# A change to a kernel

A Trainium2 kernel in raw Bass. Each change is traced through the code before it is run; then its result is given, and at the end why.

## The inputs

From the reference program:

~~~python
kernel_name = 'mk_sandwich_d1_jaxref_r4_5d108b'
~~~

The reference program's inputs, by name, type and shape:

~~~text
L0_attn_x: float32 [8, 2048, 256]
L0_attn_time_decay: float32 [256]
L0_attn_time_first: float32 [256]
L0_attn_time_mix_k: float32 [1, 1, 256]
L0_attn_time_mix_v: float32 [1, 1, 256]
L0_attn_time_mix_r: float32 [1, 1, 256]
L0_attn_Wk: float32 [256, 256]
L0_attn_Wv: float32 [256, 256]
L0_attn_Wr: float32 [256, 256]
L0_attn_Wo: float32 [256, 256]
L0_ffn_router_w: float32 [256, 8]
L0_ffn_w1: float32 [8, 256, 256]
L0_ffn_w2: float32 [8, 256, 256]
L0_ffn_shared_gate_up: float32 [256, 512]
L0_ffn_shared_down: float32 [256, 256]
L0_ffn_shared_gate_w: float32 [256, 1]
~~~

## The kernel

This version passes the check below. Parts that the changes do not touch are left out, as marked.

~~~python
from contextlib import ExitStack
import concourse.bass as bass
from concourse import mybir
ALU = mybir.AluOpType
ACT = mybir.ActivationFunctionType
AX_X = mybir.AxisListType.X
F32 = mybir.dt.float32
F32R = mybir.dt.float32r
U32 = mybir.dt.uint32
P = 128
# ... lines 11 to 30 stand in the diff
    def index(self):
        return self.base + self.off
def rwkv_moe(nc, x, decay, u_in, mix_k, mix_v, mix_r, wkT, wvT, wrT, woT, router, w1, w2,
             gate_up, down, gate_w, out):
    B, T, D = x.shape
    E = w1.shape[0]
    H = D // P
    NCH = B * T // TC
    assert D == 256 and E == 8 and T == CARRY * TC and NCH % CARRY == 0
    SLOTS = E + 1
    RW = E + 2
    x_v = x.rearrange("b (c j p) d -> (b c) p j d", j=NT, p=P)
    out_v = out.rearrange("b (c j p) d -> (b c) p j d", j=NT, p=P)
    with ExitStack() as ctx:
        def sb(name, shape, dt=F32):
            return ctx.enter_context(nc.sbuf_tensor(name, shape, dt))
# ... lines 47 to 55 stand in the diff
        mxh = sb("mxh", [P, H, TC], F32R)
        mxl = sb("mxl", [P, H, TC], F32R)
        kk = sb("kk", [P, H, TC])
        vv = sb("vv", [P, H, TC])
        tr = sb("tr", [P, H, TC])
        st = sb("st", [P, 3, H, TC + 1])
        be = sb("be", [P, H, TC])
        ee = sb("ee", [P, H, TC])
        x1 = sb("x1", [P, 2, NT, D])
        h2h = sb("h2h", [P, H, TC], F32R)
        h2l = sb("h2l", [P, H, TC], F32R)
        hf = sb("hf", [P, 2, TC])
        hh = sb("hh", [P, 2, 2, TC], F32R)
        hl = sb("hl", [P, 2, 2, TC], F32R)
        acc = sb("acc", [P, NT, D])
        fin = sb("fin", [P, NT, D])
# ... lines 72 to 83 stand in the diff
        mv = sb("mv", [P, 4, NT, 2])
        var = sb("var", [P, 4, NT])
        rstd = sb("rstd", [P, 4, NT])
        lg = sb("lg", [P, NT, RW])
# ... lines 88 to 90 left out
        ex = sb("ex", [P, NT, E])
        pw = sb("pw", [P, NT, E])
# ... lines 93 to 97 left out
        PA = [ctx.enter_context(nc.psum_tensor(f"PA{i}", [P, TC], F32)) for i in range(4)]
        Z = [ctx.enter_context(nc.psum_tensor(f"Z{i}", [P, TC], F32)) for i in range(2)]
        Y = [ctx.enter_context(nc.psum_tensor(f"Y{i}", [P, TC], F32)) for i in range(2)]
        nrm_r = nrm[:, :].rearrange("p (j d) -> p j d", j=NT)
        nrm_c = nrm[:, :].rearrange("p (a t) -> p a t", a=H)
        def view(t, piece, off, n):
            a = piece * PIECE + off
            return t[:, a:a + H * n].rearrange("p (a n) -> p a n", a=H)
        def both(piece, off, n):
            return view(wh, piece, off, n), view(wl, piece, off, n)
        Wk, Wv, Wr, Wo = (both(i // 2, (i % 2) * H * D, D) for i in range(4))
        W1 = [both(2 + e // 2, (e % 2) * H * D, D) for e in range(E)]
        W2 = [both(6 + e // 2, (e % 2) * H * D, D) for e in range(E)]
        Wg = both(10, 0, 2 * D)
        Wd = both(11, 0, D)
        MH = (mxh, mxl)
        stage = [kk, vv, tr, be]
        def src_mat(m):
            return m.rearrange("(a p) n -> p a n", p=P)
        loads = [[(0, src_mat(wkT)), (H * D, src_mat(wvT))], [(0, src_mat(wrT)), (H * D, src_mat(woT))]]
        for w in (w1, w2):
            for e in range(0, E, 2):
                loads.append([(0, src_mat(w[e])), (H * D, src_mat(w[e + 1]))])
        loads.append([(0, src_mat(gate_up))])
        loads.append([(0, src_mat(down))])
        s_const = sem("s_const")
        s_held = [sem("s_held_pool"), sem("s_held_dve")]
        s_vec = sem("s_vec")
        s_prep = sem("s_prep")
        s_aprep = sem("s_aprep")
# ... lines 128 to 134 stand in the diff
        s_nx = sem("s_nx")
        s_T1 = sem("s_T1")
        s_hT = sem("s_hT")
        s_dif = sem("s_dif")
        s_mix = sem("s_mix")
        s_mxh = sem("s_mxh")
        s_mxl = sem("s_mxl")
        s_proj = sem("s_proj")
# ... lines 143 to 149 left out
        s_lag = sem("s_lag")
        s_E = sem("s_E")
        s_bv = sem("s_bv")
        s_scan = sem("s_scan")
        s_ev = sem("s_ev")
        s_num = sem("s_num")
        s_den = sem("s_den")
        s_rec = sem("s_rec")
# ... lines 158 to 161 left out
        s_O = sem("s_O")
        s_on = sem("s_on")
        s_x1 = sem("s_x1")
        s_h2 = sem("s_h2")
        s_T2 = sem("s_T2")
        s_h2h = sem("s_h2h")
        s_h2l = sem("s_h2l")
        s_rt = sem("s_rt")
        s_lg = sem("s_lg")
        s_route = sem("s_route")
        s_pw = sem("s_pw")
# ... lines 173 to 179 left out
        s_acc = sem("s_acc")
        s_fin = sem("s_fin")
        s_fo = sem("s_fo")
# ... lines 183 to 189 stand in the diff
                for q in range(CARRY):
                    body(Chunk(i * CARRY, 2 + q), Chunk(i * CARRY, 1 + q))
# ... lines 192 to 197 stand in the diff
            with nc.allow_non_contiguous_dma(reason="small vectors, once"):
                for i, v in enumerate((mix_k, mix_v, mix_r)):
                    sp.dma_start(vec[:, i, :], v.rearrange("o t (a p) -> p (o t a)", p=P)).then_inc(s_vec, 16)
                for i, v in enumerate((u_in, decay)):
                    sp.dma_start(vec[:, 3 + i, :], v.rearrange("(a p) -> p a", p=P)).then_inc(s_vec, 16)
                sp.wait_ge(s_const, 3)
                sp.dma_start(rwf[:, :, 0:E], src_mat(router)).then_inc(s_vec, 16)
                sp.dma_start(rwf[:, :, E:E + 1], src_mat(gate_w)).then_inc(s_vec, 16)
            for n, parts in enumerate(loads):
                if n >= 4:
                    sp.wait_ge(s_wh, n - 3)
                    sp.wait_ge(s_wl, n - 3)
                for off, src in parts:
# ... lines 211 to 229 stand in the diff
            nc.gpsimd.memset(ident[:, :], 0.0).then_inc(s_const, 1)
            pool.wait_ge(s_const, 1)
# ... lines 232 to 282 stand in the diff
                pool.wait_ge(s_x1, m.nth(1, 1))
# ... lines 284 to 294 stand in the diff
            act.wait_ge(s_vec, 16 * 7)
            nc.scalar.activation(negw[:, :], vec[:, 4, :], ACT.Exp).then_inc(s_aprep, 1)
            copy(rwh[:, :, :], rwf[:, :, :]).then_inc(s_aprep, 1)
            filled = [0] * 4
            for n, parts in enumerate(loads):
                filled[n % 4] += 16 * len(parts)
                act.wait_ge(s_wld[n % 4], filled[n % 4])
# ... lines 302 to 309 stand in the diff
                    act.wait_ge(s_mix, c.back(1).nth(6, 6))
                start = c.off % CARRY == 0
                if start:
                    copy(hT[:, :, 0], zero[:, :]).then_inc(s_hT, 1)
                else:
                    copy(hT[:, :, 0], hT[:, :, TC]).then_inc(s_hT, 1)
                act.wait_ge(s_hT, c.nth(3, 1))
                for a in range(H):
                    act.wait_ge(s_T1, c.nth(2, a + 1))
                    copy(hT[:, a, 1:TC + 1], PA[a][:, :]).then_inc(s_hT, 1)
            def mix_high(c, i):
                act.wait_ge(s_mix, c.nth(6, 2 * i + 2))
                if i:
                    act.wait_ge(s_proj, c.nth(6, 2 * i))
                elif c.has(1):
                    act.wait_ge(s_O, c.back(1).nth(2, 2))
                copy(mxh[:, :, :], nrm_c).then_inc(s_mxh, 1)
            def evacuate(c, i):
                if c.has(1):
                    act.wait_ge(s_gt, c.back(1).nth(1, 1))
                for a in range(H):
                    act.wait_ge(s_proj, c.nth(6, 2 * i + a + 1))
                    src = PA[(2 + 2 * i + a) % 4]
                    if i < 2:
                        copy((kk, vv)[i][:, a, :], src[:, :]).then_inc(s_kvr, 1)
                    else:
                        nc.scalar.activation(tr[:, a, :], src[:, :], ACT.Tanh, scale=0.5).then_inc(s_kvr, 1)
            def exps(c):
                act.wait_ge(s_kP, c.nth(1, 1))
                nc.scalar.activation(be[:, :, :], be[:, :, :], ACT.Exp).then_inc(s_be, 1)
                act.wait_ge(s_dP, c.nth(1, 1))
# ... lines 341 to 347 stand in the diff
            def rw_high(c):
                act.wait_ge(s_rw, c.nth(1, 1))
                act.wait_ge(s_proj, c.nth(6, 6))
                copy(mxh[:, :, :], nrm_c).then_inc(s_rwh, 1)
            def h2_high(c):
                for a in range(H):
# ... lines 354 to 360 stand in the diff
                    act.wait_ge(s_z, m.nth(2 * (E + 2), 2 * s + f + 1))
                    if s:
                        act.wait_ge(s_hl, m.nth(2 * SLOTS, 2 * (s - 1) + f + 1))
                    elif m.has(1):
                        act.wait_ge(s_hl, m.back(1).nth(2 * SLOTS, 2 * E + f + 1))
                    nc.scalar.activation(hf[:, f, :], Z[f][:, :], ACT.Silu).then_inc(s_hs, 1)
                    if s < E:
                        high(m, s, f)
            def high(m, s, f):
# ... lines 370 to 375 left out
                elif m.has(1):
                    act.wait_ge(s_y, m.back(1).nth(2 * SLOTS, 2 * (SLOTS - 1 - s % 2) + 2))
                copy(hh[:, s % 2, f, :], hf[:, f, :]).then_inc(s_hh, 1)
            def body(c, m):
                def part(s):
# ... lines 381 to 390 stand in the diff
                part(3)
                evacuate(c, 1)
# ... lines 393 to 395 left out
                part(5)
                part(6)
# ... lines 398 to 421 stand in the diff
                w = sum(H * src.shape[2] for _, src in parts)
# ... lines 423 to 431 stand in the diff
                dve.wait_ge(s_bst[n], c.nth(NT, NT))
                dve.sem_inc(s_held[1], 1)
                for j in range(NT):
                    V.bn_aggr(mv[:, n, j, :], bst[:, n, j, :]).then_inc(s_mv[n], 1)
            def normed(n, c, out_tile, tile, done):
                dve.wait_ge(s_rstd[n], c.nth(2, 2))
# ... lines 438 to 461 stand in the diff
                    dve.wait_ge(s_den, c.back(1).nth(1, 1))
                    dve.wait_ge(s_num, c.back(1).nth(1, 1))
                if start:
                    V.memset(st[:, 0, :, 0:1], -1e30).then_inc(s_carry, 1)
                    V.memset(st[:, 1:3, :, 0:1], 0.0).then_inc(s_carry, 1)
                else:
                    V.tensor_copy(st[:, 0, :, 0:1], st[:, 0, :, TC:TC + 1]).then_inc(s_carry, 1)
                    V.tensor_copy(st[:, 1:3, :, 0:1], st[:, 1:3, :, TC:TC + 1]).then_inc(s_carry, 1)
                dve.wait_ge(s_carry, c.nth(2, 2))
                for a in range(H):
                    dve.wait_ge(s_kvr, c.nth(6, a + 1))
                    V.tensor_tensor_scan(st[:, 0, a, 1:TC + 1], negw[:, a:a + 1].to_broadcast([P, TC]),
                                         kk[:, a, :], st[:, 0, a, 0:1], ALU.add, ALU.max).then_inc(s_P, 1)
                dve.wait_ge(s_P, c.nth(2, 2))
                V.tensor_tensor(be[:, :, :], kk[:, :, :], st[:, 0, :, 1:TC + 1], ALU.subtract).then_inc(s_kP, 1)
# ... lines 477 to 483 stand in the diff
                    V.tensor_tensor_scan(st[:, 1, a, 1:TC + 1], dif[:, a, :], be[:, a, :], st[:, 1, a, 0:1],
                                         ALU.mult, ALU.add).then_inc(s_scan, 1)
                dve.wait_ge(s_bv, c.nth(1, 1))
                for a in range(H):
# ... lines 488 to 527 stand in the diff
                    step[0] += 1
# ... lines 529 to 537 stand in the diff
                    last = V.max(top[:, j, :], lg[:, j, 0:E])
                done(last)
                after(1)
                done(V.tensor_tensor(ex[:, :, :], lg[:, :, 0:E], top[:, :, 0:1].to_broadcast([P, NT, E]),
                                     ALU.subtract))
                for j in range(NT):
                    last = V.max_index(idx[:, j, :], top[:, j, :], lg[:, j, 0:E])
                done(last)
                after(3)
                done(V.tensor_copy(idf[:, :, :], idx[:, :, :]))
                after(4)
                V.tensor_tensor(m1[:, :, :], iota8[:, :, :], idf[:, :, 0:1].to_broadcast([P, NT, E]), ALU.is_equal)
                done(V.tensor_tensor(m2[:, :, :], iota8[:, :, :], idf[:, :, 1:2].to_broadcast([P, NT, E]),
                                     ALU.is_equal))
                after(5)
                done(V.tensor_tensor(m1[:, :, :], m1[:, :, :], m2[:, :, :], ALU.add))
                dve.wait_ge(s_pw, c.nth(1, 1))
                done(V.tensor_reduce(ssum[:, :], pw[:, :, :], AX_X, ALU.add))
                after(7)
                V.reciprocal(ssum[:, :], ssum[:, :])
                done(V.tensor_tensor(m2[:, :, :], m1[:, :, :], pw[:, :, :], ALU.mult))
                after(8)
                done(V.tensor_tensor(cw[:, :, 0:E], m2[:, :, :],
                                     ssum[:, :].unsqueeze(2).to_broadcast([P, NT, E]), ALU.mult))
                dve.wait_ge(s_sg, c.nth(1, 1))
                done(V.tensor_scalar(cw[:, :, E], sgt[:, :], 0.5, 0.5, ALU.mult, ALU.add))
                assert step[0] == NROUTE
            def low(m, s):
                for f in range(2):
                    dve.wait_ge(s_hh, m.nth(2 * SLOTS, 2 * s + f + 1))
                    V.tensor_tensor(hl[:, s % 2, f, :], hf[:, f, :], hh[:, s % 2, f, :].bitcast(F32),
                                    ALU.subtract).then_inc(s_hl, 1)
            def shared_hidden(m):
                for f in range(2):
                    dve.wait_ge(s_hs, m.nth(2 * SLOTS, 2 * E + f + 1))
                    dve.wait_ge(s_z, m.nth(2 * (E + 2), 2 * (E + 1) + f + 1))
                    V.tensor_tensor(hf[:, f, :], hf[:, f, :], Z[f][:, :], ALU.mult).then_inc(s_hu, 1)
            def gather(m, s):
                if s == 0:
                    dve.wait_ge(s_route, m.nth(NROUTE, NROUTE))
                    if m.has(1):
                        dve.wait_ge(s_fin, m.back(1).nth(NT, NT))
                for j in range(NT):
                    if j % 2 == 0:
                        dve.wait_ge(s_y, m.nth(2 * SLOTS, 2 * s + j // 2 + 1))
                    y = Y[j // 2][:, (j % 2) * D:(j % 2 + 1) * D]
                    if s == 0:
                        V.tensor_scalar(acc[:, j, :], y, cw[:, j, 0:1], None, ALU.mult).then_inc(s_acc, 1)
                    else:
                        dve.wait_ge(s_acc, m.nth(NT * SLOTS, NT * (s - 1) + j + 1))
                        V.scalar_tensor_tensor(out=acc[:, j, :], in0=y, scalar=cw[:, j, s:s + 1],
                                               in1=acc[:, j, :], op0=ALU.mult, op1=ALU.add).then_inc(s_acc, 1)
            def final(m):
                dve.wait_ge(s_acc, m.nth(NT * SLOTS, NT * SLOTS))
                stats(3, m, lambda j: acc[:, j, :])
                if m.has(1):
                    dve.wait_ge(s_out, m.back(1).nth(16, 16))
                normed(3, m, lambda j: fin[:, j, :], lambda j: acc[:, j, :], s_fin)
            def body(c, m):
# ... lines 597 to 647 stand in the diff
            def product(out_ap, terms, first=True, last=True):
                todo = []
                for (lh, ll), (rh, rl) in terms:
                    todo += [(lh, rh), (lh, rl), (ll, rh)]
# ... lines 652 to 668 stand in the diff
                if i == 0:
                    if c.has(1):
# ... lines 671 to 676 stand in the diff
                for e in range(H):
                    product(PA[(2 + 2 * i + e) % 4][:, :],
                            [((W[0][:, a, e * P:(e + 1) * P], W[1][:, a, e * P:(e + 1) * P]),
                              (mxh[:, a, :], mxl[:, a, :])) for a in range(H)]).then_inc(s_proj, 1)
            def out_product(c):
# ... lines 682 to 684 left out
                for j in range(NT):
                    ins = product(PA[j // 2][:, (j % 2) * D:(j % 2 + 1) * D],
                                  [((mxh[:, a, j * P:(j + 1) * P], mxl[:, a, j * P:(j + 1) * P]),
                                    (Wo[0][:, a, :], Wo[1][:, a, :])) for a in range(H)])
                    if j % 2:
                        ins.then_inc(s_O, 1)
# ... lines 691 to 700 stand in the diff
                                    (rwh[:, a, :], rwl[:, a, :])) for a in range(H)])
                ins.then_inc(s_rt, 1)
            def hidden(m, s):
                W, off = (W1[s], 0) if s < E else (Wg, (s - E) * D)
                if s == 0:
                    pe.wait_ge(s_h2l, m.nth(2, 2))
                for f in range(2):
                    if s:
                        pe.wait_ge(s_hs, m.nth(2 * SLOTS, 2 * (s - 1) + f + 1))
                    elif m.has(1):
                        pe.wait_ge(s_hu, m.back(1).nth(2, f + 1))
                    cols = slice(off + f * P, off + (f + 1) * P)
                    product(Z[f][:, :], [((W[0][:, a, cols], W[1][:, a, cols]), (h2h[:, a, :], h2l[:, a, :]))
                                         for a in range(H)]).then_inc(s_z, 1)
            def outputs(m, s):
                W = W2[s] if s < E else Wd
                pe.wait_ge(s_hl, m.nth(2 * SLOTS, 2 * s + 2))
                for j in range(NT):
                    if j % 2 == 0:
                        if s:
                            pe.wait_ge(s_acc, m.nth(NT * SLOTS, NT * (s - 1) + j + 2))
                        elif m.has(1):
                            pe.wait_ge(s_acc, m.back(1).nth(NT * SLOTS, NT * E + j + 2))
                    ins = product(Y[j // 2][:, (j % 2) * D:(j % 2 + 1) * D],
                                  [((hh[:, s % 2, f, j * P:(j + 1) * P], hl[:, s % 2, f, j * P:(j + 1) * P]),
# ... lines 726 to 760 stand in the diff
                router_product(c)
            def tail(m):
                for s in range(E + 2):
                    hidden(m, s)
# ... lines 765 to 771 stand in the diff
_FFN = ["L0_ffn_router_w", "L0_ffn_w1", "L0_ffn_w2", "L0_ffn_shared_gate_up", "L0_ffn_shared_down",
        "L0_ffn_shared_gate_w"]
# ... lines 774 to 790 left out
~~~

## The check

Each version is built for the chip and then run in the instruction-level simulator with its race detector on. The run must end, and the outputs must be finite and agree with the reference within bounds. A version can fail by a data race, a semaphore race, a deadlock, NaN or inf, wrong values, a read of memory that it has not written, or a refusal by the build. The simulator fills memory that was never written with NaN and refuses most reads of bytes that still belong to an earlier tile. The race detector takes semaphore waits and drains, with what follows from them, as order. Queue order serves between TensorE's matmuls and transposes, except in the row-tile case below; on another engine it does not order a compute instruction's write after an earlier compute instruction's read, whatever the distance. It also counts as data races, when nothing orders them, two engines on one PSUM bank and 32-partition quadrant, reads included; two matmuls from different row tiles of one tiling mode into one bank and quadrant; and two Pool instructions in which different Q7 cores both read or both write the same 16 partitions, the cores being counted from each operand's start partition. A wait on an engine's compute instruction covers its earlier compute instructions. Most reads of SBUF or PSUM bytes last written under another tensor's name are refused, padding included.

## Change 1, to the kernel above

~~~diff
--- before.py
+++ after.py
@@ -11,20 +11,20 @@
 TC = 512
 NT = TC // P
 EPS = 1e-5
-EMAX = 40.0
+EBOUND = 2.0 ** 57
 PIECE = 1024
 CARRY = 4
-EULER = 2.718281828459045
 class Chunk:
     def __init__(self, base, off):
         self.base, self.off = base, off
     def nth(self, per, k):
         return self.base * per + (self.off * per + k)
+    def pair(self, per, k):
+        return self.base * (per // 2) + (self.off // 2 * per + k)
+    def ahead(self, n):
+        return Chunk(self.base, self.off + n)
     def back(self, n):
         return Chunk(self.base, self.off - n)
-    @property
-    def first(self):
-        return not isinstance(self.base, int) or self.off > 0
     def has(self, n):
         return not isinstance(self.base, int) or self.off >= n
     @property
@@ -47,9 +47,10 @@
         def sem(name):
             return ctx.enter_context(nc.semaphore(name))
         WP = 12
-        wh = sb("wh", [P, WP * PIECE], F32R)
-        wl = sb("wl", [P, WP * PIECE], F32R)
-        xin = sb("xin", [P, NT, D])
+        wh = sb("wh", [P, WP * PIECE - H * D], F32R)
+        wl = sb("wl", [P, WP * PIECE - H * D], F32R)
+        xin = sb("xin", [P, 2, NT, D])
+        nx = sb("nx", [P, NT, D])
         nrm = sb("nrm", [P, NT * D])
         hT = sb("hT", [P, H, TC + 1])
         dif = sb("dif", [P, H, TC])
@@ -72,12 +73,10 @@
         ident = sb("ident", [P, P])
         vec = sb("vec", [P, 5, H])
         negw = sb("negw", [P, H])
-        lim = sb("lim", [P, H])
         rwf = sb("rwf", [P, H, RW])
         rwh = sb("rwh", [P, H, RW], F32R)
         rwl = sb("rwl", [P, H, RW], F32R)
         iota8 = sb("iota8", [P, NT, E])
-        euler = sb("euler", [P, NT, E])
         mhalf = sb("mhalf", [P, NT])
         zero = sb("zero", [P, H])
         bst = sb("bst", [P, 4, NT, 6])
@@ -128,7 +127,7 @@
         s_wld = [sem(f"s_wld{i}") for i in range(4)]
         s_wh = sem("s_wh")
         s_wl = sem("s_wl")
-        s_x = sem("s_x")
+        s_x = [sem("s_x0"), sem("s_x1in")]
         s_bst = [sem(f"s_bst{i}") for i in range(4)]
         s_mv = [sem(f"s_mv{i}") for i in range(4)]
         s_rstd = [sem(f"s_rstd{i}") for i in range(4)]
@@ -183,7 +182,9 @@
         s_out = sem("s_out")
         NROUTE = 10
         LOOP = NCH - CARRY
-        def program(eng, body, tail):
+        def program(eng, body, tail, front=None):
+            if front is not None:
+                front(Chunk(0, 0))
             body(Chunk(0, 0), None)
             body(Chunk(0, 1), Chunk(0, 0))
             with eng.Fori(0, LOOP // CARRY) as i:
@@ -192,6 +193,8 @@
             for c in range(LOOP + 2, NCH):
                 body(Chunk(0, c), Chunk(0, c - 1))
             tail(Chunk(0, NCH - 1))
+        def follows(c, n):
+            return not isinstance(c.base, int) or c.off + n < NCH
         block = ctx.enter_context(nc.Block())
         @block.sync
         def _(sp):
@@ -211,19 +214,21 @@
                     w = src.shape[2]
                     dst = stage[n % 4][:, :, :].rearrange("p a t -> p (a t)")[:, off:off + H * w]
                     sp.dma_start(dst.rearrange("p (a n) -> p a n", a=H), src).then_inc(s_wld[n % 4], 16)
-                if n == 1:
-                    sp.dma_start(xin[:, :, :], x_v[0]).then_inc(s_x, 16)
+                if n < 2:
+                    sp.dma_start(xin[:, n, :, :], x_v[n]).then_inc(s_x[n], 16)
             def body(c, m):
+                if m is not None and m.has(1):
+                    store(m.back(1))
                 sp.wait_ge(s_x1, c.nth(1, 1))
-                last = isinstance(c.base, int) and c.off == NCH - 1
-                if not last:
-                    sp.dma_start(xin[:, :, :], x_v[c.base + (c.off + 1)]).then_inc(s_x, 16)
-                if m is not None:
-                    store(m)
+                if follows(c, 2):
+                    sp.dma_start(xin[:, c.off % 2, :, :], x_v[c.ahead(2).index]).then_inc(s_x[c.off % 2], 16)
             def store(m):
                 sp.wait_ge(s_fo, m.nth(1, 1))
                 sp.dma_start(out_v[m.index], fin[:, :, :]).then_inc(s_out, 16)
-            program(sp, body, store)
+            def tail(m):
+                store(m.back(1))
+                store(m)
+            program(sp, body, tail)
             sp.wait_ge(s_out, 16 * NCH)
         @block.gpsimd
         def _(pool):
@@ -232,51 +237,59 @@
             nc.gpsimd.affine_select(out=ident[:, :], in_=ident[:, :], compare_op=ALU.not_equal, fill=1.0,
                                     base=0, pattern=[[-1, P]], channel_multiplier=1).then_inc(s_const, 1)
             nc.gpsimd.memset(rwf[:, :, :], 0.0).then_inc(s_const, 1)
-            nc.gpsimd.memset(euler[:, :, :], EULER).then_inc(s_const, 1)
             nc.gpsimd.memset(mhalf[:, :], -0.5).then_inc(s_const, 1)
             nc.gpsimd.memset(zero[:, :], 0.0).then_inc(s_const, 1)
             for e in range(E):
                 nc.gpsimd.memset(iota8[:, :, e:e + 1], float(e)).then_inc(s_const, 1)
-            pool.wait_ge(s_const, 6 + E)
-            pool.wait_ge(s_prep, 2)
+            pool.wait_ge(s_const, 5 + E)
             def norm_scale(n, c):
                 pool.wait_ge(s_mv[n], c.nth(NT, NT))
                 pool.sem_inc(s_held[0], 1)
                 nc.gpsimd.tensor_scalar(var[:, n, :], mv[:, n, :, 1], EPS, None, ALU.add).then_inc(s_rstd[n], 1)
                 pool.wait_ge(s_rstd[n], c.nth(2, 1))
                 nc.gpsimd.tensor_tensor(rstd[:, n, :], var[:, n, :], mhalf[:, :], ALU.pow).then_inc(s_rstd[n], 1)
-            def attention(c):
-                norm_scale(0, c)
+            def mix_low(c, i):
+                pool.wait_ge(s_mxh, c.nth(3, i + 1))
+                if i:
+                    pool.wait_ge(s_proj, c.nth(6, 2 * i))
+                elif c.has(1):
+                    pool.wait_ge(s_O, c.back(1).nth(2, 2))
+                nc.gpsimd.tensor_tensor(mxl[:, :, :], nrm_c, mxh[:, :, :].bitcast(F32),
+                                        ALU.subtract).then_inc(s_mxl, 1)
+            def front(c):
                 pool.wait_ge(s_hT, c.nth(3, 3))
                 if c.has(1):
                     pool.wait_ge(s_scan, c.back(1).nth(4, 4))
                 nc.gpsimd.tensor_tensor(dif[:, :, :], hT[:, :, 1:TC + 1], hT[:, :, 0:TC],
                                         ALU.subtract).then_inc(s_dif, 1)
+                mix_low(c, 0)
+            def attention(c, m):
+                mix_low(c, 1)
+                if m is not None and m.has(1):
+                    final(m.back(1))
+                mix_low(c, 2)
                 pool.wait_ge(s_P, c.nth(2, 2))
                 pool.wait_ge(s_mix, c.nth(6, 6))
                 nc.gpsimd.tensor_tensor(dif[:, :, :], st[:, 0, :, 1:TC + 1], st[:, 0, :, 0:TC],
                                         ALU.subtract).then_inc(s_dP, 1)
                 if c.has(1):
                     pool.wait_ge(s_rw, c.back(1).nth(1, 1))
-                nc.gpsimd.tensor_tensor(ee[:, :, :], kk[:, :, :], st[:, 0, :, 0:TC],
-                                        ALU.subtract).then_inc(s_lag, 1)
-                pool.wait_ge(s_lag, c.nth(3, 1))
-                pool.sem_inc(s_held[0], 1)
-                for a in range(H):
-                    nc.gpsimd.tensor_scalar(ee[:, a, :], ee[:, a, :], lim[:, a:a + 1], None,
-                                            ALU.min).then_inc(s_lag, 1)
+                first = int(c.off % CARRY == 0)
+                if first:
+                    pool.sem_inc(s_held[0], 1)
+                    nc.gpsimd.memset(ee[:, :, 0:1], 0.0).then_inc(s_lag, 1)
+                nc.gpsimd.tensor_tensor(ee[:, :, first:TC], kk[:, :, first:TC], st[:, 0, :, first:TC],
+                                        ALU.subtract).then_inc(s_lag, 2 - first)
                 pool.wait_ge(s_ev, c.nth(1, 1))
                 pool.wait_ge(s_scan, c.nth(4, 4))
-                nc.gpsimd.tensor_tensor(ee[:, :, :], ee[:, :, :], st[:, 1, :, 0:TC], ALU.add).then_inc(s_den, 1)
                 nc.gpsimd.tensor_tensor(vv[:, :, :], vv[:, :, :], st[:, 2, :, 0:TC], ALU.add).then_inc(s_num, 1)
                 norm_scale(1, c)
+                if follows(c, 1):
+                    norm_scale(0, c.ahead(1))
                 pool.wait_ge(s_on, c.nth(NT, NT))
-                nc.gpsimd.tensor_tensor(x1[:, c.off % 2, :, :], x1[:, c.off % 2, :, :], xin[:, :, :],
+                nc.gpsimd.tensor_tensor(x1[:, c.off % 2, :, :], x1[:, c.off % 2, :, :], xin[:, c.off % 2, :, :],
                                         ALU.add).then_inc(s_x1, 1)
                 norm_scale(2, c)
-            def route(c):
-                pool.wait_ge(s_route, c.nth(NROUTE, 2))
-                nc.gpsimd.tensor_tensor(pw[:, :, :], euler[:, :, :], ex[:, :, :], ALU.pow).then_inc(s_pw, 1)
             def final(m):
                 norm_scale(3, m)
                 pool.wait_ge(s_fin, m.nth(NT, NT))
@@ -284,11 +297,16 @@
                 nc.gpsimd.tensor_tensor(fin[:, :, :], fin[:, :, :], x1[:, m.off % 2, :, :],
                                         ALU.add).then_inc(s_fo, 1)
             def body(c, m):
-                attention(c)
-                if m is not None:
-                    final(m)
-                route(c)
-            program(pool, body, final)
+                attention(c, m)
+                if follows(c, 1):
+                    front(c.ahead(1))
+            def tail(m):
+                final(m.back(1))
+                final(m)
+            def begin(c):
+                norm_scale(0, c)
+                front(c)
+            program(pool, body, tail, begin)
         @block.scalar
         def _(act):
             copy = nc.scalar.copy
@@ -302,8 +320,8 @@
                 w = sum(H * src.shape[2] for _, src in parts)
                 flat = stage[n % 4][:, :, :].rearrange("p a t -> p (a t)")
                 copy(wh[:, n * PIECE:n * PIECE + w], flat[:, 0:w]).then_inc(s_wh, 1)
-            act.wait_ge(s_const, 6 + E)
-            act.wait_ge(s_prep, 3)
+            act.wait_ge(s_const, 5 + E)
+            act.wait_ge(s_prep, 2)
             act.wait_ge(s_wl, WP)
             def transposed(c):
                 if c.has(1):
@@ -341,7 +359,7 @@
                 for a in range(H):
                     nc.scalar.activation(dif[:, a, :], dif[:, a, :], ACT.Exp, scale=-1.0,
                                          bias=negw[:, a:a + 1]).then_inc(s_al, 1)
-                act.wait_ge(s_lag, c.nth(3, 3))
+                act.wait_ge(s_lag, c.nth(2, 2))
                 for a in range(H):
                     nc.scalar.activation(ee[:, a, :], ee[:, a, :], ACT.Exp, scale=1.0,
                                          bias=vec[:, 3, a:a + 1]).then_inc(s_E, 1)
@@ -354,7 +372,8 @@
                     act.wait_ge(s_T2, c.nth(2, a + 1))
                     copy(h2h[:, a, :], PA[2 + a][:, :]).then_inc(s_h2h, 1)
             def gate(c):
-                act.wait_ge(s_lg, c.nth(1, 1))
+                act.wait_ge(s_route, c.nth(NROUTE, 2))
+                nc.scalar.activation(pw[:, :, :], ex[:, :, :], ACT.Exp).then_inc(s_pw, 1)
                 nc.scalar.activation(sgt[:, :], lg[:, :, E], ACT.Tanh, scale=0.5).then_inc(s_sg, 1)
             def silu(m, s):
                 for f in range(2):
@@ -381,10 +400,10 @@
                     if m is not None:
                         silu(m, s)
                 part(0)
-                transposed(c)
+                mix_high(c, 1)
+                if m is not None:
+                    gate(m)
                 part(1)
-                mix_high(c, 0)
-                mix_high(c, 1)
                 part(2)
                 evacuate(c, 0)
                 mix_high(c, 2)
@@ -398,24 +417,31 @@
                 rw_high(c)
                 part(7)
                 part(8)
+                if follows(c, 1):
+                    transposed(c.ahead(1))
                 if m is not None:
                     for f in range(2):
                         high(m, E, f)
                 h2_high(c)
-                gate(c)
+                if follows(c, 1):
+                    mix_high(c.ahead(1), 0)
+            def begin(c):
+                transposed(c)
+                mix_high(c, 0)
             def tail(m):
-                for s in range(E + 1):
+                silu(m, 0)
+                gate(m)
+                for s in range(1, E + 1):
                     silu(m, s)
                 for f in range(2):
                     high(m, E, f)
-            program(act, body, tail)
+            program(act, body, tail, begin)
         @block.vector
         def _(dve):
             V = nc.vector
             dve.wait_ge(s_vec, 16 * 7)
             dve.wait_ge(s_aprep, 2)
             V.tensor_scalar(negw[:, :], negw[:, :], -1.0, None, ALU.mult).then_inc(s_prep, 1)
-            V.tensor_scalar(lim[:, :], vec[:, 3, :], -1.0, EMAX, ALU.mult, ALU.add).then_inc(s_prep, 1)
             V.tensor_tensor(rwl[:, :, :], rwf[:, :, :], rwh[:, :, :].bitcast(F32), ALU.subtract).then_inc(s_prep, 1)
             for n, parts in enumerate(loads):
                 dve.wait_ge(s_wh, n + 1)
@@ -423,9 +449,9 @@
                 flat = stage[n % 4][:, :, :].rearrange("p a t -> p (a t)")
                 V.tensor_tensor(wl[:, n * PIECE:n * PIECE + w], flat[:, 0:w],
                                 wh[:, n * PIECE:n * PIECE + w].bitcast(F32), ALU.subtract).then_inc(s_wl, 1)
-            dve.wait_ge(s_prep, 3)
+            dve.wait_ge(s_prep, 2)
             dve.wait_ge(s_wl, WP)
-            dve.wait_ge(s_const, 6 + E)
+            dve.wait_ge(s_const, 5 + E)
             def stats(n, c, tile):
                 for j in range(NT):
                     V.bn_stats(bst[:, n, j, :], tile(j)).then_inc(s_bst[n], 1)
@@ -438,24 +464,24 @@
                 for j in range(NT):
                     V.tensor_scalar(out_tile(j), tile(j), mv[:, n, j, 0:1], rstd[:, n, j:j + 1],
                                     ALU.subtract, ALU.mult).then_inc(done, 1)
+            def stats_x(c):
+                dve.wait_ge(s_x[c.off % 2], c.pair(16, 16))
+                stats(0, c, lambda j: xin[:, c.off % 2, j, :])
             def norm_x(c):
-                dve.wait_ge(s_x, c.nth(16, 16))
-                stats(0, c, lambda j: xin[:, j, :])
                 if c.has(1):
-                    dve.wait_ge(s_T2, c.back(1).nth(2, 2))
-                normed(0, c, lambda j: nrm_r[:, j, :], lambda j: xin[:, j, :], s_nx)
+                    dve.wait_ge(s_T1, c.back(1).nth(2, 2))
+                normed(0, c, lambda j: nx[:, j, :], lambda j: xin[:, c.off % 2, j, :], s_nx)
             def mix(c, i):
                 if i == 0:
                     dve.wait_ge(s_dif, c.nth(1, 1))
-                    dve.wait_ge(s_T1, c.nth(2, 2))
+                    if c.has(1):
+                        dve.wait_ge(s_T2, c.back(1).nth(2, 2))
                 else:
                     dve.wait_ge(s_mxh, c.nth(3, i))
                     dve.wait_ge(s_mxl, c.nth(3, i))
                 for a in range(H):
                     V.scalar_tensor_tensor(out=nrm_c[:, a, :], in0=dif[:, a, :], scalar=vec[:, i, a:a + 1],
                                            in1=hT[:, a, 0:TC], op0=ALU.mult, op1=ALU.add).then_inc(s_mix, 1)
-                dve.wait_ge(s_mxh, c.nth(3, i + 1))
-                V.tensor_tensor(mxl[:, :, :], nrm_c, mxh[:, :, :].bitcast(F32), ALU.subtract).then_inc(s_mxl, 1)
             def running_max(c):
                 start = c.off % CARRY == 0
                 if c.has(1):
@@ -477,7 +503,7 @@
             def scans(c):
                 dve.wait_ge(s_be, c.nth(1, 1))
                 dve.wait_ge(s_kvr, c.nth(6, 4))
-                dve.wait_ge(s_lag, c.nth(3, 1))
+                dve.wait_ge(s_lag, c.nth(2, 2))
                 V.tensor_tensor(kk[:, :, :], be[:, :, :], vv[:, :, :], ALU.mult).then_inc(s_bv, 1)
                 for a in range(H):
                     dve.wait_ge(s_al, c.nth(2, a + 1))
@@ -488,40 +514,55 @@
                     V.tensor_tensor_scan(st[:, 2, a, 1:TC + 1], dif[:, a, :], kk[:, a, :], st[:, 2, a, 0:1],
                                          ALU.mult, ALU.add).then_inc(s_scan, 1)
                 dve.wait_ge(s_E, c.nth(2, 2))
-                V.tensor_tensor(vv[:, :, :], ee[:, :, :], vv[:, :, :], ALU.mult).then_inc(s_ev, 1)
-            def reciprocals(c):
+                V.scalar_tensor_tensor(out=vv[:, :, :], in0=ee[:, :, :], scalar=EBOUND, in1=vv[:, :, :],
+                                       op0=ALU.min, op1=ALU.mult).then_inc(s_ev, 1)
+                dve.wait_ge(s_ev, c.nth(1, 1))
+                dve.wait_ge(s_scan, c.nth(4, 2))
+                V.scalar_tensor_tensor(out=ee[:, :, :], in0=ee[:, :, :], scalar=EBOUND, in1=st[:, 1, :, 0:TC],
+                                       op0=ALU.min, op1=ALU.add).then_inc(s_den, 1)
+            def reciprocals(c, a):
                 dve.wait_ge(s_den, c.nth(1, 1))
-                V.reciprocal(ee[:, :, :], ee[:, :, :]).then_inc(s_rec, 1)
+                V.reciprocal(ee[:, a, :], ee[:, a, :]).then_inc(s_rec, 1)
             def receptance(c):
                 dve.wait_ge(s_num, c.nth(1, 1))
                 dve.wait_ge(s_kvr, c.nth(6, 6))
                 V.scalar_tensor_tensor(out=vv[:, :, :], in0=tr[:, :, :], scalar=1.0, in1=vv[:, :, :],
                                        op0=ALU.add, op1=ALU.mult).then_inc(s_gt, 1)
-                dve.wait_ge(s_rec, c.nth(1, 1))
+                dve.wait_ge(s_rec, c.nth(2, 2))
                 dve.wait_ge(s_gt, c.nth(1, 1))
                 V.scalar_tensor_tensor(out=nrm_c, in0=vv[:, :, :], scalar=0.5, in1=ee[:, :, :],
                                        op0=ALU.mult, op1=ALU.mult).then_inc(s_rw, 1)
                 dve.wait_ge(s_rwh, c.nth(1, 1))
+                dve.wait_ge(s_proj, c.nth(6, 6))
                 V.tensor_tensor(mxl[:, :, :], nrm_c, mxh[:, :, :].bitcast(F32), ALU.subtract).then_inc(s_rwl, 1)
-            def norm_out(c):
+            def norms(c):
                 def tile(j):
                     return PA[j // 2][:, (j % 2) * D:(j % 2 + 1) * D]
+                def row(j):
+                    return x1[:, c.off % 2, j, :]
                 dve.wait_ge(s_O, c.nth(2, 2))
                 stats(1, c, tile)
+                if follows(c, 1):
+                    stats_x(c.ahead(1))
                 if c.has(2):
                     dve.wait_ge(s_fo, c.back(2).nth(1, 1))
-                normed(1, c, lambda j: x1[:, c.off % 2, j, :], tile, s_on)
-            def norm_h2(c):
+                normed(1, c, row, tile, s_on)
+                if follows(c, 1):
+                    norm_x(c.ahead(1))
                 dve.wait_ge(s_x1, c.nth(1, 1))
-                stats(2, c, lambda j: x1[:, c.off % 2, j, :])
+                stats(2, c, row)
                 dve.wait_ge(s_rwh, c.nth(1, 1))
                 dve.wait_ge(s_rwl, c.nth(1, 1))
-                normed(2, c, lambda j: nrm_r[:, j, :], lambda j: x1[:, c.off % 2, j, :], s_h2)
+                normed(2, c, lambda j: nrm_r[:, j, :], row, s_h2)
             def h2_low(c):
                 for a in range(H):
                     dve.wait_ge(s_h2h, c.nth(2, a + 1))
                     V.tensor_tensor(h2l[:, a, :], PA[2 + a][:, :], h2h[:, a, :].bitcast(F32),
                                     ALU.subtract).then_inc(s_h2l, 1)
+            def logits(c):
+                dve.wait_ge(s_rt, c.nth(1, 1))
+                V.tensor_copy(lg[:, :, :], PA[0][:, 0:NT * RW].rearrange("p (j e) -> p j e", j=NT)
+                              ).then_inc(s_lg, 1)
             def route(c):
                 step = [0]
                 def done(ins):
@@ -529,9 +570,6 @@
                     ins.then_inc(s_route, 1)
                 def after(k):
                     dve.wait_ge(s_route, c.nth(NROUTE, k))
-                dve.wait_ge(s_rt, c.nth(1, 1))
-                V.tensor_copy(lg[:, :, :], PA[0][:, 0:NT * RW].rearrange("p (j e) -> p j e", j=NT)
-                              ).then_inc(s_lg, 1)
                 dve.wait_ge(s_lg, c.nth(1, 1))
                 dve.sem_inc(s_held[1], 1)
                 for j in range(NT):
@@ -597,51 +635,59 @@
                 def part(f, s):
                     if m is not None:
                         f(m, s)
-                norm_x(c)
                 part(low, 0)
+                mix(c, 1)
+                if m is not None:
+                    route(m)
                 part(low, 1)
-                mix(c, 0)
+                if m is not None and m.has(1):
+                    final(m.back(1))
                 part(gather, 0)
-                mix(c, 1)
+                mix(c, 2)
                 part(low, 2)
                 part(gather, 1)
-                mix(c, 2)
+                running_max(c)
                 part(low, 3)
                 part(gather, 2)
-                running_max(c)
+                scans(c)
                 part(low, 4)
                 part(gather, 3)
-                scans(c)
+                reciprocals(c, 0)
                 part(low, 5)
                 part(gather, 4)
-                reciprocals(c)
+                reciprocals(c, 1)
                 part(low, 6)
                 part(gather, 5)
                 receptance(c)
                 part(low, 7)
                 part(gather, 6)
+                norms(c)
+                part(gather, 7)
                 if m is not None:
                     shared_hidden(m)
                 part(low, 8)
-                part(gather, 7)
-                norm_out(c)
-                norm_h2(c)
+                h2_low(c)
+                if follows(c, 1):
+                    mix(c.ahead(1), 0)
                 part(gather, 8)
-                h2_low(c)
-                if m is not None:
-                    final(m)
-                route(c)
+                logits(c)
+            def begin(c):
+                stats_x(c)
+                norm_x(c)
+                mix(c, 0)
             def tail(m):
-                for s in range(E):
+                low(m, 0)
+                route(m)
+                final(m.back(1))
+                for s in range(1, E):
                     low(m, s)
-                    if s:
-                        gather(m, s - 1)
+                    gather(m, s - 1)
                 shared_hidden(m)
                 low(m, E)
                 gather(m, E - 1)
                 gather(m, E)
                 final(m)
-            program(dve, body, tail)
+            program(dve, body, tail, begin)
         @block.tensor
         def _(pe):
             mm = nc.tensor.matmul
@@ -652,17 +698,17 @@
                 for n, (l, r) in enumerate(todo):
                     ins = mm(out_ap, l, r, start=(n == 0), stop=(n == len(todo) - 1))
                 return ins
-            def transposes(c, banks, done):
+            def transposes(rows, banks, done):
                 for a in range(H):
                     for j in range(NT):
                         ins = nc.tensor.transpose(PA[banks + a][:, j * P:(j + 1) * P],
-                                                  nrm_r[:, j, a * P:(a + 1) * P], ident[:, :])
+                                                  rows[:, j, a * P:(a + 1) * P], ident[:, :])
                     ins.then_inc(done, 1)
             def T1(c):
                 pe.wait_ge(s_nx, c.nth(NT, NT))
                 if c.has(1):
-                    pe.wait_ge(s_lg, c.back(1).nth(1, 1))
-                transposes(c, 0, s_T1)
+                    pe.wait_ge(s_on, c.back(1).nth(NT, NT))
+                transposes(nx, 0, s_T1)
             def proj(c, i):
                 pe.wait_ge(s_mxh, c.nth(3, i + 1))
                 pe.wait_ge(s_mxl, c.nth(3, i + 1))
@@ -671,6 +717,8 @@
                         pe.wait_ge(s_h2l, c.back(1).nth(2, 2))
                 elif i == 1:
                     pe.wait_ge(s_hT, c.nth(3, 3))
+                    if c.has(1):
+                        pe.wait_ge(s_lg, c.back(1).nth(1, 1))
                 else:
                     pe.wait_ge(s_kvr, c.nth(6, 2))
                 W = (Wk, Wv, Wr)[i]
@@ -691,10 +739,13 @@
             def T2(c):
                 pe.wait_ge(s_h2, c.nth(NT, NT))
                 pe.wait_ge(s_kvr, c.nth(6, 6))
-                transposes(c, 2, s_T2)
+                transposes(nrm_r, 2, s_T2)
             def router_product(c):
                 pe.wait_ge(s_h2l, c.nth(2, 2))
-                pe.wait_ge(s_on, c.nth(NT, NT))
+                if follows(c, 1):
+                    pe.wait_ge(s_hT, c.ahead(1).nth(3, 3))
+                else:
+                    pe.wait_ge(s_on, c.nth(NT, NT))
                 for j in range(NT):
                     ins = product(PA[0][:, j * RW:(j + 1) * RW],
                                   [((h2h[:, a, j * P:(j + 1) * P], h2l[:, a, j * P:(j + 1) * P]),
@@ -726,35 +777,31 @@
                                     (W[0][:, f, :], W[1][:, f, :])) for f in range(2)])
                     if j % 2:
                         ins.then_inc(s_y, 1)
-            pe.wait_ge(s_const, 6 + E)
-            pe.wait_ge(s_prep, 3)
+            pe.wait_ge(s_const, 5 + E)
+            pe.wait_ge(s_prep, 2)
             pe.wait_ge(s_wl, WP)
             def body(c, m):
                 def part(f, s):
                     if m is not None:
                         f(m, s)
                 part(hidden, 0)
-                T1(c)
+                proj(c, 0)
                 part(hidden, 1)
                 part(outputs, 0)
-                proj(c, 0)
                 part(hidden, 2)
+                proj(c, 1)
                 part(outputs, 1)
-                proj(c, 1)
                 part(hidden, 3)
                 part(outputs, 2)
                 proj(c, 2)
-                part(hidden, 4)
-                part(outputs, 3)
-                part(hidden, 5)
-                part(outputs, 4)
-                part(hidden, 6)
-                part(outputs, 5)
-                part(hidden, 7)
-                part(outputs, 6)
+                for s in range(4, E):
+                    part(hidden, s)
+                    part(outputs, s - 1)
                 out_product(c)
                 part(hidden, 8)
                 part(outputs, 7)
+                if follows(c, 1):
+                    T1(c.ahead(1))
                 part(hidden, 9)
                 T2(c)
                 part(outputs, 8)
@@ -765,7 +812,7 @@
                     if s and s <= E:
                         outputs(m, s - 1)
                 outputs(m, E)
-            program(pe, body, tail)
+            program(pe, body, tail, T1)
 _VECTORS = ["L0_attn_time_decay", "L0_attn_time_first", "L0_attn_time_mix_k", "L0_attn_time_mix_v",
             "L0_attn_time_mix_r"]
 _TURNED = ["L0_attn_Wk", "L0_attn_Wv", "L0_attn_Wr", "L0_attn_Wo"]
~~~

### Trace

1. Hunks in order.
- Constants: `EMAX` and `EULER` go, `EBOUND` comes; `pair` and `ahead` are added to `Chunk`.
- Buffers: `wh`/`wl` shrink by `H * D`, `xin` doubles, `nx` is new, `lim` and `euler` go. `s_x` becomes two semaphores.
- `program` gains `front`; `follows` is new.
- SP: prefetch two chunks ahead; the store moves one body later.
- Pool: constants 5+E; takes `mix_low`, the `ee` memset and early `norm_scale(0)`; `final` is delayed; loses `ee` min/add and `pow`.
- ACT: `gate` does Exp for `pw`; `transposed` and `mix_high(…,0)` run for the next chunk.
- DVE: bound and denominator, split reciprocal, `norms`, `logits`; `route(m)` and `final(m.back(1))` come in the next body.
- PE: T1 is ahead and reads `nx`; router and proj 1 waits change.

2. Space. Bytes per partition: `wh`+`wl` 11776·4·2 = 94208; `xin` 8192, `nx` 4096, `nrm` 4096 give 110592; `hT` 4104, `dif` 4096, `mxh/mxl` 8192, `kk/vv/tr` 12288, `st` 12312, `be/ee` 8192 give 159776; `x1` 8192, `h2h/h2l` 8192, `hf` 4096, `hh/hl` 16384, `acc/fin` 8192 give 204832; `ident` 512. The printed small tensors add 1336, and those in the omitted lines, sized by use, about 0.8 to 1 KB. The total is about 207.6 KB against 212992 bytes (208 KiB, which the Trainium skill's SBUF page gives as the approximate usable size). It fits. The last weight piece starts at 11·1024 = 11264 and ends at 11776, exactly the new width; `Wd` views 512 columns.

3. Constants. Pool increments: ident memset, select, rwf, mhalf, zero = 5, plus 8 for iota. The waits for all of them say `5 + E`. `s_prep` now has negw and rwl, and waits say 2. Pool no longer reads `lim`, so its dropped `s_prep` wait orders nothing.

4. `xin`. Chunk 0 needs `s_x[0]` at 16, chunk 1 `s_x[1]` at 16, chunk 2 `s_x[0]` at 32. `pair(16,16)` gives `base*8 + off//2*16 + 16`: base 4, off 2 (chunk 6) gives 64, the fourth even load. The load of c+2 follows `sp.wait_ge(s_x1, c.nth(1, 1))`. That Pool add waits `s_on(c)`, issued on DVE after `stats_x(c)` and `norm_x(c)`, so both xin readers are done. The loop's last chunk is NCH-3, loading NCH-1; `follows` stops the rest. One load is in flight per semaphore.

5. Stores. Body 2 stores 0, body NCH-1 stores NCH-3, the tail stores NCH-2 and NCH-1: total NCH. `fin` for c-2 is written by DVE in body c after `s_out` of c-3, stored in SP body c-1. No cycle: SP's `s_x1(c-1)` wait comes after that store.

6. `nx` and T1. `norm_x(c+1)` waits `s_T1(c)` before overwriting `nx`. T1(c+1) writes PA0/PA1 after `s_on(c)`, when DVE has finished both PSUM reads. ACT copies them out; router(c) waits `s_hT` of c+1 before PA0; `logits` reads; proj(c+1,1) waits `s_lg(c)`. For the last chunk the router falls back on `s_on`. PA2/PA3: proj 0 after `s_h2l(c-1)`, proj 2 after `s_kvr` 2, T2 after `s_kvr` 6. No bank is touched by two engines at once. The `out_product` wait lines are left out and unchanged.

7. `nrm`. mix(c+1,0) waits `s_T2(c)`. mix 1 and 2 wait both `s_mxh` and `s_mxl`, so ACT and Pool readers are done. `receptance` writes `nrm_c` after `s_kvr` 6, which follows proj 2, which waited both third splits.

8. `mxl` on Pool. The `nrm_c` read is ordered by `s_mxh`, whose ACT copy waited `s_mix`. The write waits `s_proj` 2i, or `s_O(c-1)` for i=0. DVE's own mxl write now has `dve.wait_ge(s_proj, c.nth(6, 6))`. All operands are SBUF with partition start 0, so Pool may take them. An F32R output on Pool is new; the Trainium skill does not say it is barred.

9. `ee`. At off 0 or 4, memset column 0 (+1) and subtract 1:512 (+1); otherwise one subtract +2. `s_lag` is 2 per chunk and every wait is `nth(2, 2)`, so completion order of the pair cannot matter. The skill's overview names compute increments of 1; whether the builder refuses 2 is not shown, a residual risk. At a sequence start the states are 0, so output is e·v/e = v for any e; 0 serves as well as the old clamp. Is the bound equal? 2^57 is near e^40, now applied through `min` in both the product into `vv` and the sum into `ee`. Can Exp reach inf first? At later steps the previous maximum holds the previous key less decay, so `kk - P` stays moderate for ordinary keys.

10. Denominator. `vv` is formed from min(ee), then `s_ev` is waited before `ee` is overwritten; `s_scan` 2 covers both `st[1]` scans. Pool adds `st[2]` to `vv` after `s_ev` and `s_scan` 4. The next carry waits `s_den` and `s_num`. The reciprocal runs per half, two increments, and `receptance` waits 2. The next Pool write to `ee` waits `s_rw`.

11. `route(m)` now precedes `final(m.back(1))`. Is `cw` overwritten while gather(m-1,8) still reads it? Queue order would not cover it on DVE. But `logits(m)` is issued after that gather, and `route` begins with `dve.wait_ge(s_lg, c.nth(1, 1))`; a wait on an engine's compute instruction, here the `V.tensor_copy` of `logits(m)`, covers its earlier compute instructions, so the reads are done. `ex`/`pw`: ACT waits `s_route` 10m+2 and DVE waits `s_pw` and `s_sg`. `logits(c)` overwrites `lg` after DVE has waited `s_sg(c-1)`, so ACT's lg read is done.

12. `acc`. gather(m,0) waits `s_fin(m-1)`, issued just before it. `mv`/`rstd` of index 0: Pool's write waits `s_mv[0]` of c+1, following normed(0,c). `x1[c%2]` is rewritten after `s_fo(c-2)`.

13. Deadlock, middle body. low 0 → mix 1 → ACT mix_high 1 → gate after route step 2 → silu 1 → low 1; Pool mix_low 1 needs proj 0 only, then final. PE hidden 2 precedes proj 1, outputs 1 needs gather 0, which needs outputs 0: fine. scans needs exps, dP and lag; Pool reaches them after mix_low 2 (proj 1). The ACT lines 393 to 395 are left out, but either placement of silu 4 needs low 3, hidden 4 and outputs 2, issued before scans.

14. End of body. norms needs the load of c+1 (issued in SP body c-1) and Pool's scales in the order 1, 0, x1, 2, matching DVE's. T1(c+1) gets `s_nx` inside norms, before shared_hidden needs hidden 9. ACT's transposed precedes high 8, and T1 precedes hidden 9. T2 → h2_high → h2_low. Pool's front sets `dif` before DVE's mix(c+1,0); its mix_low 0 needs mix_high 0, after h2_high. Body 0 (m None) is fed by the `begin` functions; the tail repeats low 0, route, final, gather in matching orders.

15. Weighing. No ordering fault, cycle or wrong index was found. The riskiest new access is the `cw` overwrite in the moved `route`, closed by the `s_lg` wait. What remains is a builder refusal over the increment of 2 or Pool's F32R output, neither supported by a stated rule for the build. The forecast is a pass.

Verdict before the run: it passes the check (chance of passing: 85 in 100).

### Result

The version passed the check.

## Why change 1 passed

A near version produced NaN or inf:

~~~text
NonfiniteError: dt.float32@ee_set:[[1024, 128], [1, 512]]_acted has 128 nonfinite elements, 0.1953125%
~~~

From that version to this one (the hunks that bear on the fault; 11 others are left out):

~~~diff
--- before.py
+++ after.py
@@ -270,6 +275,10 @@
                 if c.has(1):
                     pool.wait_ge(s_rw, c.back(1).nth(1, 1))
-                nc.gpsimd.tensor_tensor(ee[:, :, :], kk[:, :, :], st[:, 0, :, 0:TC],
-                                        ALU.subtract).then_inc(s_lag, 1)
+                first = int(c.off % CARRY == 0)
+                if first:
+                    pool.sem_inc(s_held[0], 1)
+                    nc.gpsimd.memset(ee[:, :, 0:1], 0.0).then_inc(s_lag, 1)
+                nc.gpsimd.tensor_tensor(ee[:, :, first:TC], kk[:, :, first:TC], st[:, 0, :, first:TC],
+                                        ALU.subtract).then_inc(s_lag, 2 - first)
                 pool.wait_ge(s_ev, c.nth(1, 1))
                 pool.wait_ge(s_scan, c.nth(4, 4))
@@ -350,5 +360,5 @@
                     nc.scalar.activation(dif[:, a, :], dif[:, a, :], ACT.Exp, scale=-1.0,
                                          bias=negw[:, a:a + 1]).then_inc(s_al, 1)
-                act.wait_ge(s_lag, c.nth(1, 1))
+                act.wait_ge(s_lag, c.nth(2, 2))
                 for a in range(H):
                     nc.scalar.activation(ee[:, a, :], ee[:, a, :], ACT.Exp, scale=1.0,
@@ -491,5 +504,5 @@
                 dve.wait_ge(s_be, c.nth(1, 1))
                 dve.wait_ge(s_kvr, c.nth(6, 4))
-                dve.wait_ge(s_lag, c.nth(1, 1))
+                dve.wait_ge(s_lag, c.nth(2, 2))
                 V.tensor_tensor(kk[:, :, :], be[:, :, :], vv[:, :, :], ALU.mult).then_inc(s_bv, 1)
                 for a in range(H):
~~~

The easiest place to break was the lag exponent at a sequence start. `V.memset(st[:, 0, :, 0:1], -1e30)` seeds the running maximum, so an unguarded `kk - st` in column 0 is about 1e30. The old kernel limited that before Exp with `lim` and `ALU.min`. The change removes that clamp and applies `EBOUND` only to Exp's result.

What keeps it finite is `nc.gpsimd.memset(ee[:, :, 0:1], 0.0)` when `c.off % CARRY == 0`, with the subtract starting at column `first`. Exp then gives exp(u). The carried sums in `st[:, 1:3]` are 0 there, so numerator over denominator is v for any finite positive weight.

The near version subtracts over all columns. Its message names `ee` under a [128, 512] pattern with 128 nonfinite elements: 128/65536 = 0.1953125%, one column over 128 partitions. That fits column 0 of one half in an Exp output. A later minimum like this version's `EBOUND` one would bound an inf, but the check stops at the nonfinite value itself.

The rule comes from the message and the task's check: a nonfinite value in an Exp output fails. The -1e30 comes from the code. Both increment paths total 2 (1+1 or 2), which the two `s_lag` waits `nth(2, 2)` match.

On a chip. No chip run of this version is shown, and a pass in the simulator leaves that open.

The trace in hindsight. Step 9 decided it, but only partly: it justified the zero column through the zero states and never named the -1e30 seed or the resulting inf. Step 15 ranked the `cw` overwrite as the main risk instead.

False in step 9: "the previous maximum holds the previous key less decay". The scan takes max(previous + `negw`, `kk`), so it holds at least the previous key itself, undecayed.

False in step 2: "The printed small tensors add 1336". They add 1496; 160 bytes, the size of `lg`, are missing. The fit stands.

Too narrow in step 13: "Pool mix_low 1 needs proj 0 only". It also waits `s_mxh` at `c.nth(3, i + 1)`, so it needs ACT's `mix_high(c, 1)`, which comes before `gate` in ACT's queue and closes no cycle.

The result settles the doubts over the increment of 2 and Pool's F32R output for this build and simulator only. Steps 2, 6 and 13 touched left-out lines.

To carry over. When a clamp moves from before an Exp to after it, trace the seed values (here -1e30 at each sequence start) into the Exp input, because this check rejects an intermediate inf even if a later minimum would bound it.
